# A change to a kernel

A Trainium2 kernel in raw Bass. Each change is traced through the code before it is run; then its result is given, and at the end why.

## The inputs

From the reference program:

~~~python
kernel_name = 'mk_gnn_resnorm_d2_gnn_r8_f12e94'
~~~

The reference program's inputs, by name, type and shape:

~~~text
x: float32 [12500, 256]
src: int32 [200000]
dst: int32 [200000]
L0_gnn_W1: float32 [256, 256]
L0_gnn_att_src1: float32 [1, 4, 64]
L0_gnn_att_dst1: float32 [1, 4, 64]
L0_gnn_b1: float32 [256]
L0_gnn_W2: float32 [256, 256]
L0_gnn_att_src2: float32 [1, 4, 64]
L0_gnn_att_dst2: float32 [1, 4, 64]
L0_gnn_b2: float32 [256]
L1_gnn_W_lin: float32 [256, 256]
L1_gnn_b_lin: float32 [256]
L1_gnn_W_gat: float32 [256, 256]
L1_gnn_attn_l: float32 [8, 32]
L1_gnn_attn_r: float32 [8, 32]
L1_gnn_gat_bias: float32 [256]
~~~

## The kernel

This version passes the check below. Parts that the changes do not touch are left out, as marked.

~~~python
import concourse.bass as bass
from concourse import mybir
from contextlib import ExitStack
F32 = mybir.dt.float32
BF16 = mybir.dt.bfloat16
I32 = mybir.dt.int32
ALU = mybir.AluOpType
ACT = mybir.ActivationFunctionType
AX = mybir.AxisListType
ENG = mybir.EngineType
P = 128
N_NODES = 12500
N_EDGES = 200000
D = 256
G = 16
TILES = -(-N_EDGES // (P * G)) * G
WINDOWS = TILES // G
BLOCKS = -(-N_NODES // P)
NODES_PAD = BLOCKS * P
EDGES_PAD = TILES * P
SG = -(-TILES // P)
ROWS = SG * P
EXTRAS = 3
SLOTS = G + EXTRAS
ACC_W = D + 8
ADS_W = 24
MASKS = 4
BUFS = 3
REGIONS = 4
BANK = 512
AT_LAST, AT_CODE, AT_SRC, COL_W = SLOTS, SLOTS + G, SLOTS + 2 * G, SLOTS + 3 * G
KINDS = 3
BACK, PASS_W = 2 * G, KINDS * G
REGION_ROW, AD_ROW, WINDOW_ROW = 0, 32, 64
W_FLAG, W_AD, W_TILE, W_OWN, WIN = 4, 5, 8, 11, 16
FAR = 32768.0
TABLES_AT = 45
BIG = 1e30
SLOPE = 0.2
OUT_SLOPE = 0.01
EPS = 1e-5
def build_program(nc, t):
    top = ExitStack()
    def sbuf(stack, name, shape, dtype):
        return stack.enter_context(nc.sbuf_tensor(name, shape, dtype))
    def psum(stack, name, shape, dtype=F32):
        return stack.enter_context(nc.psum_tensor(name, shape, dtype))
    def sem(name):
        return top.enter_context(nc.semaphore(name))
    table = [nc.dram_tensor(f"table{L}", (NODES_PAD, D + H), F32).ap() for L, H in enumerate((4, 4, 8))]
    resid_dram = nc.dram_tensor("resid", (NODES_PAD, D), F32).ap()
    rel_dram = nc.dram_tensor("rel_rows", (ROWS // G, SLOTS * P), BF16).ap()
    mask_dram = nc.dram_tensor("mask_rows", (ROWS, MASKS * P), BF16).ap()
    col_dram = nc.dram_tensor("edge_cols", (P, WINDOWS * COL_W), F32).ap()
    pass_dram = nc.dram_tensor("pass_rows", (ROWS // G, PASS_W), BF16).ap()
    win_dram = nc.dram_tensor("window_rows", (WINDOWS, WIN), I32).ap()
# ... lines 57 to 67 left out
    def link_on(engine, s, start=0):
        n = [start]
        def link(ins):
            n[0] += 1
            ins.then_inc(s, 1)
            engine.wait_ge(s, n[0])
        link.n = n
        return link
# ... lines 76 to 79 left out
    def tile_tables(ph):
        o = 0
        def scratch(n):
            nonlocal o
            o += n
            assert o <= BLOCKS * ACC_W
            return acc[:, o - n:o]
# ... lines 87 to 96 left out
        first, last = (edges[:, :, k, :].bitcast(F32) for k in (1, 2))
        ones_t = sbuf(ph, "ones_t", [P, 1], F32)
        own = sbuf(ph, "own_first", [P, 2, SG], I32)
# ... lines 100 to 120 left out
        def start(sp):
            sp.dma_start(win_in[:], t["window_ends"]).then_inc(s_ends, 16)
            sp.dma_start(ends, t["tile_ends"].to_broadcast([P, 3 * TILES])).then_inc(s_ends, 16)
            sp.dma_start(own[:, 1, :], t["tile_base"]).then_inc(s_rows, 16)
            sp.dma_start(edges.rearrange("p j k e -> p (j k e)"), t["edge_rows"]).then_inc(s_rows, 16)
            sp.dma_start(dst_c, t["edge_cols"][:, 0:TILES]).then_inc(s_cols, 16)
            sp.dma_start(next_c, t["edge_cols"][:, TILES:2 * TILES]).then_inc(s_cols, 16)
            sp.dma_start(src_c, t["edge_cols"][:, 2 * TILES:]).then_inc(s_cols, 16)
        def on_pool(pool):
# ... lines 130 to 151 left out
            pool.wait_ge(s_words, 1)
            pool.dma_start(win_dram[:], win_i[0:WINDOWS, :]).then_inc(s_win, 16)
            pool.wait_ge(s_win, 32)
            pool.dma_start(off_row[WINDOW_ROW:WINDOW_ROW + 1, :], win_dram[:].rearrange("(o w) c -> o (w c)", o=1)
                           ).then_inc(s_p0o, 16)
            pool.wait_ge(s_relx, 1)
            pool.dma_start(rel_dram[0:WINDOWS, G * P:], relxb[0:WINDOWS, :]).then_inc(s_p0o, 16)
            pool.wait_ge(s_rowsout, 1)
            pool.dma_start(mask_dram[:].rearrange("(j p) m -> p j m", p=P),
# ... lines 161 to 250 left out
        def extra_columns(pe):
            pe.wait_ge(s_relx, 1)
            for e in range(EXTRAS):
                ins = nc.tensor.transpose(ps_c[:, e * P:(e + 1) * P], relx[:, e, :], ident[:])
            ins.then_inc(s_turnx, 1)
# ... lines 256 to 258 left out
    HEADS = (4, 4, 8)
    LOOPED = (True, True, False)
    NODE_STAGES = ("w", "prep", "fold", "prep_pe", "prep_act", "chain", "chain_p", "loop_term", "v1", "v2", "v3", "value",
                   "stats", "mean", "root", "rinv", "shift", "node", "turned", "xT", "mm", "row", "att", "resid")
    DEPTH = {"node": 8, "value": 14, "looprow": 3, "loopterm": 4, "resrow": 5, "xT": 3, "row": 5, "resid": 5}
# ... lines 264 to 267 left out
    def clear_semaphores():
        with nc.Block() as block:
            @block.gpsimd
            def _(pool):
                for x in [*per_layer, *s.values(), *s_node, *s_loop, *s_res, *s_row, *s_out, *s_rst]:
                    pool.sem_clear(x)
    def node_phase(before, after):
        tag = f"n{0 if before is None else before + 1}_"
        HB = None if before is None else HEADS[before]
        HA = None if after is None else HEADS[after]
# ... lines 278 to 280 left out
        with ExitStack() as ph, nc.Block() as block:
# ... lines 282 to 304 left out
            if after is not None:
                WA = D + 2 * HA
# ... lines 307 to 327 left out
            def buf(kind, b):
                return kind[b % len(kind)]
            def free(engine, s_reader, b, kind):
                if b >= len(kind):
                    engine.wait_ge(s_reader, b - len(kind) + 1)
            def heads(ap, b, H):
                return ap.rearrange("p (h c) -> p h c", h=H)
            def over(f3, b, H):
                return f3[:, b, :].unsqueeze(2).to_broadcast([P, H, D // H])
# ... lines 337 to 357 left out
            N_CONST = 16 * ((2 if after is not None else 0) + (3 if linear else 0) + (1 if before in (0, 1, 2) else 0))
            def rows_of(b):
                return slice(b * P, (b + 1) * P)
            def load(q, b):
                if before is None:
                    free(q, s["turned"], b, node)
                    q.dma_start(buf(node, b)[:], t["x_pad"][rows_of(b), :]).then_inc(buf(s_node, b), 16)
                if looped:
                    free(q, s["loop_term"], b, looprow)
                    q.dma_start(buf(looprow, b)[:], table[before][rows_of(b), 0:D]).then_inc(buf(s_loop, b), 16)
                if normed:
                    free(q, s["loop_term"] if looped else s["value"], b, resrow)
                    src = t["x_pad"] if before == 1 else resid_dram
                    q.dma_start(buf(resrow, b)[:], src[rows_of(b), :]).then_inc(buf(s_res, b), 16)
            def moved(engine, sems, b):
                engine.wait_ge(buf(sems, b), 16 * (b // len(sems) + 1))
            def all_moved(engine, sems):
                for b in range(BLOCKS - len(sems), BLOCKS):
                    moved(engine, sems, b)
            @block.sync
            def _(sp):
                if before is None:
                    tables_start(sp)
                load_constants(sp)
                for b in range(BLOCKS):
                    load(sp, b)
            @block.scalar
            def _(act):
                if before is not None and looped:
                    act.wait_ge(s["prep"], 1)
                    nc.scalar.activation(share[:], calc[0][:], ACT.Exp)
                    nc.scalar.activation(own[:], calc[1][:], ACT.Exp).then_inc(s["prep_act"], 1)
                def root(b):
                    act.wait_ge(s["mean"], b + 1)
                    free(act, s["rinv"], b, rstd)
                    nc.scalar.activation(buf(rstd, b)[:, 0:1], buf(mv, b)[:, 1:2], ACT.Sqrt, bias=eps_col[:, 0:1]
                                         ).then_inc(s["root"], 1)
                def x_turned(b):
                    act.wait_ge(s["turned"], b + 1)
                    free(act, s["mm"], b, xT)
                    if before == 0:
                        if b == 0:
                            act.wait_ge(s["w"], N_CONST)
                        for k in range(2):
                            last = nc.scalar.activation(buf(xT, b)[:, k, :], pt[b % 2][:, k * P:(k + 1) * P], ACT.Relu,
                                                        bias=bias_col[:, k:k + 1])
                    else:
                        last = nc.scalar.copy(buf(xT, b)[:].rearrange("p k e -> p (k e)"), pt[b % 2][:, 0:D])
                    last.then_inc(s["xT"], 1)
                def table_row(b):
                    act.wait_ge(s["mm"], b + 1)
                    if b >= len(row):
                        moved(act, s_row, b - len(row))
                    free(act, s["att"], b, row)
                    nc.scalar.copy(buf(row, b)[:], buf(pm, b)[:, 0:WA]).then_inc(s["row"], 1)
                def take_attention(b):
                    act.wait_ge(s["row"], b + 1)
                    nc.scalar.copy(as3[:, b, 0:HA], buf(row, b)[:, D:D + HA])
                    nc.scalar.copy(ad3[:, b, 0:HA], buf(row, b)[:, D + HA:D + 2 * HA]).then_inc(s["att"], 1)
                def store_row(b):
                    act.wait_ge(s["row"], b + 1)
                    act.dma_start(table[after][rows_of(b), :], buf(row, b)[:, 0:D + HA]).then_inc(buf(s_row, b), 16)
                def store_resid(b):
                    act.wait_ge(s["resid"], b + 1)
                    act.dma_start(resid_dram[rows_of(b), :], buf(resid, b)[:]).then_inc(buf(s_rst, b), 16)
                def scale(b):
                    act.wait_ge(s["shift"], b + 1)
                    if b >= len(node):
                        moved(act, s_out, b - len(node))
                    nc.scalar.activation(buf(node, b)[:], buf(value, b)[:], ACT.Identity, bias=buf(rstd, b)[:, 2:3],
                                         scale=buf(rstd, b)[:, 1:2]).then_inc(s["node"], 1)
                def store_out(b):
                    act.wait_ge(s["node"], b + 1)
                    n = min(P, N_NODES - b * P)
                    act.dma_start(t["out"][b * P:b * P + n, :], buf(node, b)[0:n, :]).then_inc(buf(s_out, b), 16)
# ... lines 433 to 486 left out
            def _(dve):
# ... lines 488 to 518 left out
                if after is not None:
                    dve.wait_ge(s["w"], N_CONST)
                    C = D // HA
# ... lines 522 to 551 left out
                def value_share(b):
                    free(dve, s["node"] if normed else s["turned"], b, value)
                    num = acc[:, b * ACC_W:b * ACC_W + D]
                    nc.vector.tensor_tensor(heads(buf(value, b)[:], b, HB), heads(num, b, HB), over(sh3, b, HB), ALU.mult
                                            ).then_inc(s["v1"], 1)
                def value_add(b):
                    v = buf(value, b)[:]
                    dve.wait_ge(s["v1"], b + 1)
                    if looped:
                        dve.wait_ge(s["loop_term"], b + 1)
                        nc.vector.tensor_tensor(v, v, buf(loopterm, b)[:], ALU.add).then_inc(s["value"], 1)
                def value_leaky(b):
                    v = buf(value, b)[:]
                    dve.wait_ge(s["v2"], b + 1)
                    nc.vector.scalar_tensor_tensor(v, v, OUT_SLOPE, v, ALU.mult, ALU.max).then_inc(s["v3"], 1)
                def statistics(b):
                    dve.wait_ge(s["value"], b + 1)
                    nc.vector.bn_stats(buf(stats, b)[:], buf(value, b)[:]).then_inc(s["stats"], 1)
                def mean(b):
                    dve.wait_ge(s["stats"], b + 1)
                    nc.vector.bn_aggr(buf(mv, b)[:], buf(stats, b)[:]).then_inc(s["mean"], 1)
                def rinv(b):
                    dve.wait_ge(s["root"], b + 1)
                    nc.vector.reciprocal(buf(rstd, b)[:, 1:2], buf(rstd, b)[:, 0:1]).then_inc(s["rinv"], 1)
                def shift(b):
                    dve.wait_ge(s["rinv"], b + 1)
                    nc.vector.scalar_tensor_tensor(buf(rstd, b)[:, 2:3], buf(mv, b)[:, 0:1], -1.0, buf(rstd, b)[:, 1:2],
                                                   ALU.mult, ALU.mult).then_inc(s["shift"], 1)
                def normalise(b):
                    dve.wait_ge(s["rinv"], b + 1)
                    free(dve, s["turned"], b, node)
                    free(dve, s["resid"], b, node)
                    nc.vector.tensor_scalar(buf(node, b)[:], buf(value, b)[:], buf(mv, b)[:, 0:1], buf(rstd, b)[:, 1:2], ALU.subtract, ALU.mult
                                            ).then_inc(s["node"], 1)
                def attention(b):
                    dve.wait_ge(s["row"], b + 1)
                    nc.vector.tensor_copy(as3[:, b, 0:HA], buf(row, b)[:, D:D + HA])
                    nc.vector.tensor_copy(ad3[:, b, 0:HA], buf(row, b)[:, D + HA:D + 2 * HA]).then_inc(s["att"], 1)
                def residual(b):
                    dve.wait_ge(s["mm"], b + 1)
                    if b >= len(resid):
                        moved(dve, s_rst, b - len(resid))
                    nc.vector.tensor_tensor(buf(resid, b)[:], buf(node, b)[:], buf(pr, b)[:, 0:D], ALU.add).then_inc(s["resid"], 1)
# ... lines 595 to 648 left out
                def turn_block(b):
                    if before is None:
                        moved(pe, s_node, b)
                    else:
                        pe.wait_ge(x_ready, b + 1)
                    if b >= 2:
                        pe.wait_ge(s["xT"], b - 1)
                    for k in range(2):
                        last = nc.tensor.transpose(pt[b % 2][:, k * P:(k + 1) * P], buf(x_now, b)[:, k * P:(k + 1) * P],
                                                   ident[:])
                    last.then_inc(s["turned"], 1)
# ... lines 660 to 681 left out
    STAGES = ("compact", "srcT", "onehotT", "onehot", "scan", "seg", "rowsum", "rowin", "carry", "colsum",
# ... lines 683 to 685 left out
    st = {n: sem("e_" + n) for n in STAGES}
# ... lines 687 to 695 left out
    def edge_phase(L):
        H = HEADS[L]
        C = D // H
        HG = H * G
        TW = D + H
        TOPS = LOOPED[L]
        MW = D + 2 * H if TOPS else TW
        W0 = L * WINDOWS
        N_LOAD = 16 * 3
        s_gat = [sem(f"e{L}_gathered{k}") for k in range(BUFS)]
        tag = f"e{L}_"
        with ExitStack() as ph, nc.Block() as block:
# ... lines 708 to 714 left out
            mask = [sbuf(ph, f"{tag}mask{k}", [P, MASKS, P], BF16) for k in range(BUFS)]
            passes = [sbuf(ph, f"{tag}pass{k}", [1, KINDS, H, G], BF16) for k in range(BUFS)]
            inf, inb, outf, outb = (sbuf(ph, tag + n, [1, H, G], F32) for n in ("inf", "inb", "outf", "outb"))
            nxt = sbuf(ph, tag + "nxt", [1, H, 1], F32)
# ... lines 719 to 735 left out
            def walk(engine, body):
                def at(w, k, turns, first=False):
                    regs = {}
                    def ago(n):
                        if n not in regs:
                            count = w + (W0 + 1 - n)
                            regs[n] = count if isinstance(w, int) else engine.snap(count)
                        return regs[n]
                    if isinstance(w, int):
                        body(w, k, turns, ago, first)
                    else:
                        body(w if engine is nc.gpsimd else engine.snap(w), k, engine.snap(turns), ago, first)
                for w in range(BUFS):
                    at(w, w, 1, first=w == 0)
                with engine.Fori(1, WINDOWS // BUFS) as i:
                    for k in range(BUFS):
                        at(i * BUFS + k, k, i + 1)
                for w in range(WINDOWS // BUFS * BUFS, WINDOWS):
                    at(w, w % BUFS, w // BUFS + 1)
            def wait(engine, s, n):
                if not (isinstance(n, int) and n <= 0):
                    engine.wait_ge(s, n)
            def wait_apart(engine, s, n):
                if not (isinstance(n, int) and n <= 0):
                    engine.wait_ge(s, n)
                    engine.sem_inc(s_apart, 1)
            def count(engine, n):
                return n if isinstance(n, int) else engine.snap(n)
            def words(engine, row, start, n, most):
                return nc.values_load_multi_w_load_instructions(
                    off_row[row:row + 1, bass.ds(start, n)], engines=[engine.engine], min_val=0, max_val=most,
                    skip_runtime_bounds_check_because="the tables clamp the block and the tile")[1]
            def far_count(engine, w):
                return 0 if isinstance(w, int) and w == 0 else (w * (3 * BLOCKS) - BLOCKS if isinstance(w, int)
                                                                else engine.snap(w * (3 * BLOCKS) - BLOCKS))
            @block.gpsimd
            def _(pool):
                def body(w, k, turns, ago, first):
                    pool.wait_ge(s_idx[k], turns * 16)
                    for g in range(G):
                        if g % 4 == 0:
                            wait_apart(pool, s_mm[g // 4], ago(BUFS))
                        pool.indirect_dma_start(rows[k][:, g, 0:TW], None, table[L],
                                                bass.IndirectOffsetOnAxis(ap=idx[k][:, g:g + 1], axis=0)
                                                ).then_inc(s_gat[k], 16)
                walk(pool, body)
            @block.sync
            def _(sp):
                sp.wait_ge(s_start, L + 1)
                def body(w, k, turns, ago, first):
                    wait_apart(sp, st["cols"], ago(BUFS))
                    sp.dma_start(loaded[k][:], col_dram[:, bass.ds(w * COL_W, COL_W)]).then_inc(s_idx[k], 16)
                    wait_apart(sp, st["settled"], ago(BUFS))
                    sp.dma_start(onehotT[k][:], rel_dram[bass.ds(w, 1), :].to_broadcast([P, SLOTS * P])).then_inc(s_ld[k], 16)
                    sp.dma_start(mask[k][0:HG, :, :].rearrange("p m e -> p (m e)"),
                                 mask_dram[bass.ds(w * G, G), :].unsqueeze(0).to_broadcast([H, G, MASKS * P])
                                 ).then_inc(s_ld[k], 16)
                    sp.dma_start(passes[k][:], pass_dram[bass.ds(w, 1), :].rearrange("o (d g) -> o d g", d=KINDS)
                                 .unsqueeze(2).to_broadcast([1, KINDS, H, G])).then_inc(s_ld[k], 16)
                walk(sp, body)
            @block.scalar
            def _(act):
                def lookup_rows(k, turns, done):
                    act.wait_ge(s_ld[k], turns * N_LOAD)
                    nc.scalar.activation(onehotT[k][:], onehotT[k][:], ACT.Square, bias=minus_pidx[:, 0:1]
                                         ).then_inc(st["square"], 1)
                    act.wait_ge(st["square"], done)
                    nc.scalar.activation(onehotT[k][:], onehotT[k][:], ACT.Relu, bias=one_col[:, 0:1], scale=-1.0
                                         ).then_inc(st["onehotT"], 1)
                def body(w, k, turns, ago, first):
                    now, past = ago(0), ago(1)
                    if first:
                        lookup_rows(k, turns, now)
                    act.wait_ge(s_gat[k], turns * (16 * G))
                    wait(act, st["srcT"], past)
                    nc.scalar.copy(srcc[:], rows[k][:, :, D:D + H].rearrange("p g h -> p h g")).then_inc(st["compact"], 1)
                    wait(act, st["settled"], ago(BUFS))
                    nc.scalar.copy(col[k][:], loaded[k][:, 0:AT_SRC]).then_inc(st["cols"], 1)
                    if not (isinstance(w, int) and w == WINDOWS - 1):
                        lookup_rows((k + 1) % BUFS, count(act, turns + (k + 1) // BUFS), count(act, now + 1))
                    act.wait_ge(st["gap"], now)
                    nc.scalar.activation(rows[k][:, :, D:D + H], gap[:], ACT.Exp).then_inc(st["erow"], 1)
                    wait(act, st["msg3"], past)
                    nc.scalar.activation(p_e, gap[:], ACT.Exp).then_inc(st["expo"], 1)
                    act.wait_ge(st["fmat"], now)
                    wait(act, st["rescaled"], past)
                    nc.scalar.activation(factor[:], p_small[:, 264:264 + H], ACT.Exp).then_inc(st["factor"], 1)
                walk(act, body)
            @block.tensor
            def _(pe):
                def extras(done):
                    wait_apart(pe, st["erow"], done)
                    wait_apart(pe, st["extras"], done)
                    for r in range(REGIONS):
                        nc.tensor.matmul(p_mm[:, r * BANK:r * BANK + MW], zeros[:, 0:P], zeros[:, 0:MW], start=True,
                                         stop=False, skip_group_check=True)
                    for e in range(EXTRAS):
                        r = (1 + e) * BANK
                        nc.tensor.matmul(p_mm[:, r:r + MW], onehot[:, G + e, :], xmsg[:, e, :], start=False, stop=True,
                                         skip_group_check=True)
                def product(g, k, region, done):
                    if g % 4 == 0:
                        pe.wait_ge(st[f"msg{g // 4}"], done)
                    ins = nc.tensor.matmul(p_mm[:, bass.ds(region, MW)], onehot[:, g, :], rows[k][:, g, :], start=False,
                                           stop=True, skip_group_check=True)
                    if g % 4 == 3:
                        ins.then_inc(s_mm[g // 4], 1)
                def lookup(k, slot, column, ad):
                    return nc.tensor.matmul(p_look[:, column], onehotT[k][:, slot * P:(slot + 1) * P],
                                            ad_parts[:, bass.ds(ad, 3 * H)], start=False, stop=True, skip_group_check=True)
                def far_blocks(older, younger, flag, count0, done):
                    per = (older is not None) + 2 * (younger is not None)
                    with pe.If(flag != 0):
                        if older is not None:
                            wait_apart(pe, st["erow"], done)
                        with pe.Fori(0, BLOCKS) as b:
                            n = pe.snap(b * per + count0)
                            if older is not None:
                                n = pe.snap(n + 1)
                                wait_apart(pe, s_turn, n)
                                for g in range(G):
                                    ins = nc.tensor.matmul(p_mm[:, 0:MW], onehot[:, g, :], rows[older][:, g, :],
                                                           start=g == 0, stop=g == G - 1)
                                ins.then_inc(s_done, 1)
                            if younger is not None:
                                n = pe.snap(n + 1)
                                wait_apart(pe, s_turn, n)
                                for g in range(G):
                                    ins = nc.tensor.transpose(p_mm[:, g * P:(g + 1) * P], onehot[:, g, :], ident[:])
                                ins.then_inc(s_done, 1)
                                n = pe.snap(n + 1)
                                wait_apart(pe, s_turn, n)
                                ad = pe.snap(b * ADS_W)
                                for g in range(G):
                                    ins = lookup(younger, g, slice(g * 3 * H, (g + 1) * 3 * H), ad)
                                ins.then_inc(s_done, 1)
                    with pe.Else():
                        pe.sem_inc(s_done, per * BLOCKS)
                def body(w, k, turns, ago, first):
                    now, past = ago(0), ago(1)
                    if not first:
                        regions = words(pe, REGION_ROW, (w - 1) * G, G, (REGIONS - 1) * BANK)
                    def products(q):
                        if not first:
                            for g in range(4 * q, 4 * q + 4):
                                product(g, (k - 1) % BUFS, regions[g], past)
                    wait_apart(pe, st["compact"], now)
                    wait_apart(pe, st["topread" if TOPS else "y2"], past)
                    nc.tensor.transpose(p_src[0:HG, 0:P], srcc[:].rearrange("p h g -> p (h g)"), ident[:]
                                        ).then_inc(st["srcT"], 1)
                    offs = words(pe, AD_ROW, w * G, G, (BLOCKS - 1) * ADS_W)
                    flag, *extra_ad = words(pe, WINDOW_ROW, w * WIN + W_FLAG, 1 + EXTRAS, (BLOCKS - 1) * ADS_W)
                    slots = words(pe, WINDOW_ROW, w * WIN + W_TILE, EXTRAS, G - 1)
                    wait_apart(pe, st["scan"], now)
                    wait_apart(pe, st["factor"], past)
                    for dst, col, o in ((0, fwd[:, P - 1:P], 0), (1, bwd[:, 0:1], P)):
                        last = nc.tensor.matmul(p_small[0:1, o:o + HG], col, ident[0:HG, 0:HG], start=True, stop=True)
                    last.then_inc(st["rowsum"], 1)
                    pe.wait_ge(st["onehotT"], now)
                    nc.tensor.matmul(p_look, zeros[:, 0:P], zeros[:, 0:3 * HG], start=True, stop=False, skip_group_check=True)
                    for g in range(G):
                        lookup(k, g, slice(g * 3 * H, (g + 1) * 3 * H), offs[g])
                    far_blocks(None if first else (k - 1) % BUFS, k, flag, far_count(pe, w), past)
                    for e in range(EXTRAS):
                        last = lookup(k, G + e, bass.ds(slots[e] * (3 * H), 3 * H), extra_ad[e])
                    last.then_inc(st["lookup"], 1)
                    wait_apart(pe, st["carry"], now)
                    for o, src in ((256, outf), (257, outb)):
                        last = nc.tensor.matmul(p_small[0:HG, o:o + 1], flat(src), ones_row[0:1, 0:1],
                                                start=True, stop=True)
                    last.then_inc(st["colsum"], 1)
                    if not first:
                        extras(past)
                    wait_apart(pe, st["top"], now)
                    nc.tensor.transpose(p_top[:, 0:HG], top[:], ident[0:HG, 0:HG]).then_inc(st["topT"], 1)
                    products(0)
                    products(1)
                    products(2)
                    wait_apart(pe, st["fdist"], now)
                    nc.tensor.matmul(p_small[:, 264:264 + H], first_row[:], fdiff[:], start=True, stop=True
                                     ).then_inc(st["fmat"], 1)
                    products(3)
                walk(pe, body)
                regions = words(pe, REGION_ROW, (WINDOWS - 1) * G, G, (REGIONS - 1) * BANK)
                flag, = words(pe, WINDOW_ROW, (WINDOWS - 1) * WIN + W_OWN, 1, 1)
                far_blocks((WINDOWS - 1) % BUFS, None, flag, far_count(pe, WINDOWS), W0 + WINDOWS)
                extras(W0 + WINDOWS)
                for g in range(G):
                    product(g, (WINDOWS - 1) % BUFS, regions[g], W0 + WINDOWS)
            @block.vector
            def _(dve):
                def adds(offs, done):
                    dve.wait_ge(s_mm[3], done)
                    dve.wait_ge(st["rescaled"], done)
                    for r, off in enumerate(offs):
                        sums = acc[:, bass.ds(off, MW)]
                        last = nc.vector.tensor_tensor(sums, sums, p_mm[:, r * BANK:r * BANK + MW], ALU.add)
                    last.then_inc(st["added"], 1)
                def rescale(off, done):
                    dve.wait_ge(st["factor"], done)
                    wait(dve, st["added"], done - 1 if isinstance(done, int) else count(dve, done - 1))
                    num = acc[:, bass.ds(off, D)].rearrange("p (h c) -> p h c", h=H)
                    nc.vector.tensor_tensor(num, num, factor[:].unsqueeze(2).to_broadcast([P, H, C]), ALU.mult)
                    den = acc[:, bass.ds(off + D, H)]
                    nc.vector.tensor_tensor(den, den, factor[:], ALU.mult).then_inc(st["rescaled"], 1)
                def one_hot(slot, n, k, column, nodes):
                    return nc.vector.tensor_tensor(
                        onehot[:, slot:slot + n, :], col[k][:, column:column + n].unsqueeze(2).to_broadcast([P, n, P]),
                        nodes.unsqueeze(1).to_broadcast([P, n, P]), ALU.is_equal)
                def message(k, q):
                    g4 = slice(4 * q, 4 * q + 4)
                    feats = rows[k][:, g4, 0:D].rearrange("p g (h c) -> p g h c", h=H)
                    return nc.vector.tensor_tensor(feats, feats, p_e[:, g4, :].unsqueeze(3).to_broadcast([P, 4, H, C]),
                                                   ALU.mult)
                def far_blocks(older, younger, flag, count0, steps0, done):
                    per = (older is not None) + 2 * (younger is not None)
                    if older is not None:
                        wait_apart(dve, st["extras"], done)
                    with dve.If(flag != 0):
                        nc.vector.tensor_copy(far_nodes, iota_d[:]).then_inc(s_step, 1)
                        if older is not None:
                            dve.wait_ge(st["rescaled"], done)
                            for q in range(4):
                                message(older, q)
                        with dve.Fori(0, BLOCKS) as b:
                            wait_apart(dve, s_step, dve.snap(b + (steps0 + 1)))
                            n = dve.snap(b * per + count0)
                            if older is not None:
                                for q in range(4):
                                    ins = one_hot(4 * q, 4, older, AT_CODE + 4 * q, far_nodes)
                                ins.then_inc(s_turn, 1)
                                n = dve.snap(n + 1)
                                wait_apart(dve, s_done, n)
                                sums = acc[:, bass.ds(b * ACC_W, MW)]
                                nc.vector.tensor_tensor(sums, sums, p_mm[:, 0:MW], ALU.add)
                            if younger is not None:
                                for q in range(4):
                                    ins = one_hot(4 * q, 4, younger, AT_CODE + 4 * q, far_nodes)
                                ins.then_inc(s_turn, 1)
                                n = dve.snap(n + 1)
                                wait_apart(dve, s_done, n)
                                nc.vector.tensor_copy(onehotT[younger][:, 0:G * P], p_mm[:]).then_inc(s_turn, 1)
                                n = dve.snap(n + 1)
                                wait_apart(dve, s_done, n)
                            nc.vector.tensor_scalar(far_nodes, far_nodes, float(P), None, ALU.add).then_inc(s_step, 1)
                        if older is not None:
                            nc.vector.memset(p_e, 1.0).then_inc(s_ones, 1)
                    with dve.Else():
                        dve.sem_inc(s_turn, per * BLOCKS)
                        dve.sem_inc(s_step, 1 + BLOCKS)
                        if older is not None:
                            dve.sem_inc(s_ones, 1)
                def extras(k, slots, done, before):
                    wait(dve, s_mm[0], before)
                    one_hot(G, EXTRAS, k, G, p_iota[:, 0:P])
                    dve.wait_ge(st["expo"], done)
                    if TOPS:
                        dve.wait_ge(st["topread"], done)
                    flat_rows = rows[k][:].rearrange("p g m -> p (g m)")
                    for e, slot in enumerate(slots):
                        feats = flat_rows[:, bass.ds(slot * MW, D)].rearrange("p (h c) -> p h c", h=H)
                        weight = p_e_flat[:, bass.ds(slot * H, H)].unsqueeze(2).to_broadcast([P, H, C])
                        nc.vector.tensor_tensor(xmsg[:, e, 0:D].rearrange("p (h c) -> p h c", h=H), feats, weight, ALU.mult)
                        last = nc.vector.tensor_copy(xmsg[:, e, D:MW], flat_rows[:, bass.ds(slot * MW + D, MW - D)])
                    last.then_inc(st["extras"], 1)
                def quarter(k, q, done, before):
                    wait(dve, s_mm[q], before)
                    ins = one_hot(4 * q, 4, k, 4 * q, p_iota[:, 0:P])
                    if q == 3:
                        ins.then_inc(st["settled"], 1)
                    if q == 0:
                        dve.wait_ge(s_ones, done)
                    message(k, q).then_inc(st[f"msg{q}"], 1)
                def body(w, k, turns, ago, first):
                    now, past = ago(0), ago(1)
                    second = isinstance(w, int) and w == 1
                    if not first:
                        off, = words(dve, WINDOW_ROW, (w - 1) * WIN, 1, (BLOCKS - 1) * ACC_W)
                        slots = words(dve, WINDOW_ROW, (w - 1) * WIN + W_TILE, EXTRAS, G - 1)
                        if not second:
                            offs = words(dve, WINDOW_ROW, (w - 2) * WIN, REGIONS, (BLOCKS - 1) * ACC_W)
                    flag, = words(dve, WINDOW_ROW, w * WIN + W_FLAG, 1, 2)
                    m = mask[k]
                    def quarters(q):
                        if not first:
                            quarter((k - 1) % BUFS, q, past, ago(2))
                    if not first:
                        extras((k - 1) % BUFS, slots, past, ago(2))
                    dve.wait_ge(s_ld[k], turns * N_LOAD)
                    dve.wait_ge(st["srcT"], now)
                    nc.vector.tensor_tensor_scan(fwd[:], m[0:HG, 0, :], p_src[0:HG, 0:P], -BIG, ALU.add, ALU.max)
                    nc.vector.tensor_tensor_scan(bwd[:, ::-1], m[0:HG, 1, ::-1], p_src[0:HG, ::-1], -BIG, ALU.add, ALU.max
                                                 ).then_inc(st["scan"], 1)
                    if not first and not second:
                        adds(offs, ago(2))
                    dve.wait_ge(st["scan"], now)
                    nc.vector.tensor_tensor(seg[:], fwd[:], bwd[:], ALU.max).then_inc(st["seg"], 1)
                    dve.wait_ge(st["cols"], now)
                    nc.vector.tensor_tensor(first_row[:], p_iota[0:1, 0:P], col[k][0:1, 0:1].to_broadcast([1, P]),
                                            ALU.is_equal)
                    if not first:
                        rescale(off, past)
                    far_blocks(None if first else (k - 1) % BUFS, k, flag, far_count(dve, w), count(dve, w * (1 + BLOCKS)), past)
                    quarters(0)
                    dve.wait_ge(st["rowsum"], now)
                    rf = p_small[0:1, 0:HG].rearrange("o (h g) -> o h g", g=G)
                    rb = p_small[0:1, P:P + HG].rearrange("o (h g) -> o h g", g=G)
                    if first:
                        nc.vector.memset(inf[:, :, 0:1], -BIG)
                    else:
                        nc.vector.tensor_copy(inf[:, :, 0:1], nxt[:])
                    nc.vector.tensor_copy(inf[:, :, 1:G], rf[:, :, 0:G - 1])
                    nc.vector.tensor_copy(tail[:], rf[:, :, G - 1:G])
                    nc.vector.tensor_copy(inb[:, :, 0:G - 1], rb[:, :, 1:G]).then_inc(st["rowin"], 1)
                    dve.wait_ge(st["rowin"], now)
                    pass_f, pass_b = (passes[k][:, d, :, :].rearrange("o h g -> o (h g)") for d in (0, 2))
                    nc.vector.tensor_tensor_scan(flat(outf), pass_f, flat(inf), -BIG, ALU.add, ALU.max)
                    nc.vector.tensor_tensor_scan(flat(outb)[:, ::-1], pass_b[:, ::-1], flat(inb)[:, ::-1], -BIG,
                                                 ALU.add, ALU.max).then_inc(st["carry"], 1)
                    quarters(1)
                    dve.wait_ge(st["carry"], now)
                    nc.vector.tensor_tensor(nxt[:], outf[:, :, G - 1:G], passes[k][:, 1, :, 0:1], ALU.add).then_inc(st["tail_sum"], 1)
                    dve.wait_ge(st["lookup"], now)
                    nc.vector.tensor_reduce(adst[:].rearrange("p g h -> p (g h)"),
# ... lines 1060 to 1067 left out
                    nc.vector.scalar_tensor_tensor(top[:], m[0:HG, 3, :], p_small[0:HG, 257:258], top[:], ALU.add, ALU.max
                                                   ).then_inc(st["top"], 1)
                    quarters(2)
                    dve.wait_ge(st["adst"], now)
                    nc.vector.tensor_tensor(l1[:], rows[k][:, :, D:D + H], adst[:], ALU.add).then_inc(st["y1"], 1)
# ... lines 1073 to 1086 left out
                    dve.wait_ge(st["l2"], now)
                    wait(dve, st["expo"], past)
                    nc.vector.tensor_tensor(gap[:], l1[:], l2[:], ALU.subtract).then_inc(st["dist"], 1)
                    dve.wait_ge(st["first_y"], now)
                    nc.vector.scalar_tensor_tensor(fl[:], fy[:], SLOPE, fy[:], ALU.mult, ALU.max).then_inc(st["first_l"], 1)
                    dve.wait_ge(st["dist"], now)
                    nc.vector.tensor_scalar(gap[:], gap[:], 0.0, None, ALU.min).then_inc(st["gap"], 1)
                    dve.wait_ge(st["first_l"], now)
                    nc.vector.tensor_tensor(fd[:], fl[:], l2[0:1, 0, :], ALU.subtract).then_inc(st["first_d"], 1)
                    dve.wait_ge(st["first_d"], now)
                    nc.vector.scalar_tensor_tensor(fdiff[:], m[0:1, 0, 0:1].to_broadcast([1, H]), -1.0, fd[:], ALU.is_ge, ALU.mult
                                                   ).then_inc(st["fdist"], 1)
                    quarters(3)
                nc.vector.memset(inb[:], -BIG)
                dve.sem_inc(s_start, 1)
                nc.vector.tensor_copy(p_iota[:, 0:P], iota_d[:]).then_inc(s_iota, 1)
                nc.vector.memset(acc[:], 0.0).then_inc(s_clear, 1)
                dve.wait_ge(s_clear, L + 1)
                dve.wait_ge(s_iota, L + 1)
                walk(dve, body)
                done, k = W0 + WINDOWS, (WINDOWS - 1) % BUFS
                adds(words(dve, WINDOW_ROW, (WINDOWS - 2) * WIN, REGIONS, (BLOCKS - 1) * ACC_W), done - 1)
                offs = words(dve, WINDOW_ROW, (WINDOWS - 1) * WIN, REGIONS, (BLOCKS - 1) * ACC_W)
                slots = words(dve, WINDOW_ROW, (WINDOWS - 1) * WIN + W_TILE, EXTRAS, G - 1)
                flag, = words(dve, WINDOW_ROW, (WINDOWS - 1) * WIN + W_OWN, 1, 1)
                extras(k, slots, done, done - 1)
                rescale(offs[0], done)
                far_blocks(k, None, flag, far_count(dve, WINDOWS), WINDOWS * (1 + BLOCKS), done)
                for q in range(4):
                    quarter(k, q, done, done - 1)
                adds(offs, done)
    node_phase(None, 0)
    for L in range(3):
        edge_phase(L)
        clear_semaphores()
        node_phase(L, L + 1 if L < 2 else None)
    top.close()
def kernel(x, src, dst, L0_gnn_W1, L0_gnn_att_src1, L0_gnn_att_dst1, L0_gnn_b1, L0_gnn_W2, L0_gnn_att_src2,
           L0_gnn_att_dst2, L0_gnn_b2, L1_gnn_W_lin, L1_gnn_b_lin, L1_gnn_W_gat, L1_gnn_attn_l, L1_gnn_attn_r,
           L1_gnn_gat_bias):
    import numpy as np
    import concourse.bacc as bacc
    from concourse.bass_utils import run_bass_kernel_spmd
    def flat_row(a):
        return np.ascontiguousarray(np.asarray(a).reshape(1, -1))
    x = np.asarray(x)
    x_pad = np.zeros((NODES_PAD, D), x.dtype)
    x_pad[:N_NODES] = x
    src, dst = (np.asarray(a) for a in (src, dst))
# ... lines 1136 to 1141 left out
    def row_tiles(a):
        rows = np.full((ROWS, P), NODES_PAD - 1, a.dtype)
        rows[:TILES] = a.reshape(TILES, P)
        return rows.reshape(SG, P, 1, P).transpose(1, 0, 2, 3)
    def columns(a):
        return a.reshape(TILES, P).T
# ... lines 1148 to 1154 left out
    window_ends = np.full((P, 4), NODES_PAD - 1, dst.dtype)
    window_ends[:WINDOWS] = np.stack([window_first, window_last, np.concatenate([window_first[:1], window_first[:-1]]),
                                      np.concatenate([window_first[:1], window_last[:-1]])], axis=1)
    arrays = {
# ... lines 1159 to 1167 left out
    }
    nc = bacc.Bacc("TRN2", target_bir_lowering=False, num_devices=1)
    t = {n: nc.dram_tensor(f"in_{n}", a.shape, mybir.dt.from_np(a.dtype), kind="ExternalInput").ap()
         for n, a in arrays.items()}
    t["out"] = nc.dram_tensor("result", (N_NODES, D), F32, kind="ExternalOutput").ap()
# ... lines 1173 to 1176 left out
~~~

## The check

Each version is built for the chip and then run in the instruction-level simulator with its race detector on. The run must end, and the outputs must be finite and agree with the reference within bounds. A version can fail by a data race, a semaphore race, a deadlock, NaN or inf, wrong values, a read of memory that it has not written, or a refusal by the build. The simulator fills memory that was never written with NaN and refuses most reads of bytes that still belong to an earlier tile.

## Change 1, to the kernel above

~~~diff
--- before.py
+++ after.py
@@ -873,12 +873,19 @@
                         pe.sem_inc(s_done, per * BLOCKS)
                 def body(w, k, turns, ago, first):
                     now, past = ago(0), ago(1)
+                    apart = isinstance(w, int) and w == WINDOWS - 1
                     if not first:
                         regions = words(pe, REGION_ROW, (w - 1) * G, G, (REGIONS - 1) * BANK)
-                    def products(q):
-                        if not first:
+                    def products(q, early=False):
+                        if not first and early == apart:
                             for g in range(4 * q, 4 * q + 4):
                                 product(g, (k - 1) % BUFS, regions[g], past)
+                    if apart:
+                        own, = words(pe, WINDOW_ROW, (w - 1) * WIN + W_OWN, 1, 1)
+                        far_blocks((k - 1) % BUFS, None, own, far_count(pe, w), past)
+                        extras(past)
+                        for q in range(4):
+                            products(q, True)
                     wait_apart(pe, st["compact"], now)
                     wait_apart(pe, st["topread" if TOPS else "y2"], past)
                     nc.tensor.transpose(p_src[0:HG, 0:P], srcc[:].rearrange("p h g -> p (h g)"), ident[:]
@@ -895,7 +902,11 @@
                     nc.tensor.matmul(p_look, zeros[:, 0:P], zeros[:, 0:3 * HG], start=True, stop=False, skip_group_check=True)
                     for g in range(G):
                         lookup(k, g, slice(g * 3 * H, (g + 1) * 3 * H), offs[g])
-                    far_blocks(None if first else (k - 1) % BUFS, k, flag, far_count(pe, w), past)
+                    if apart:
+                        own, = words(pe, WINDOW_ROW, w * WIN + W_OWN, 1, 1)
+                        far_blocks(None, k, own, far_count(pe, w) + BLOCKS, past)
+                    else:
+                        far_blocks(None if first else (k - 1) % BUFS, k, flag, far_count(pe, w), past)
                     for e in range(EXTRAS):
                         last = lookup(k, G + e, bass.ds(slots[e] * (3 * H), 3 * H), extra_ad[e])
                     last.then_inc(st["lookup"], 1)
@@ -904,7 +915,7 @@
                         last = nc.tensor.matmul(p_small[0:HG, o:o + 1], flat(src), ones_row[0:1, 0:1],
                                                 start=True, stop=True)
                     last.then_inc(st["colsum"], 1)
-                    if not first:
+                    if not first and not apart:
                         extras(past)
                     wait_apart(pe, st["top"], now)
                     nc.tensor.transpose(p_top[:, 0:HG], top[:], ident[0:HG, 0:HG]).then_inc(st["topT"], 1)
@@ -1016,26 +1027,39 @@
                             offs = words(dve, WINDOW_ROW, (w - 2) * WIN, REGIONS, (BLOCKS - 1) * ACC_W)
                     flag, = words(dve, WINDOW_ROW, w * WIN + W_FLAG, 1, 2)
                     m = mask[k]
-                    def quarters(q):
-                        if not first:
+                    apart = isinstance(w, int) and w == WINDOWS - 1
+                    def quarters(q, early=False):
+                        if not first and early == apart:
                             quarter((k - 1) % BUFS, q, past, ago(2))
                     if not first:
                         extras((k - 1) % BUFS, slots, past, ago(2))
+                    if apart:
+                        adds(offs, ago(2))
+                        rescale(off, past)
+                        own, = words(dve, WINDOW_ROW, (w - 1) * WIN + W_OWN, 1, 1)
+                        far_blocks((k - 1) % BUFS, None, own, far_count(dve, w), w * (1 + BLOCKS), past)
+                        for q in range(4):
+                            quarters(q, True)
                     dve.wait_ge(s_ld[k], turns * N_LOAD)
                     dve.wait_ge(st["srcT"], now)
                     nc.vector.tensor_tensor_scan(fwd[:], m[0:HG, 0, :], p_src[0:HG, 0:P], -BIG, ALU.add, ALU.max)
                     nc.vector.tensor_tensor_scan(bwd[:, ::-1], m[0:HG, 1, ::-1], p_src[0:HG, ::-1], -BIG, ALU.add, ALU.max
                                                  ).then_inc(st["scan"], 1)
-                    if not first and not second:
+                    if not first and not second and not apart:
                         adds(offs, ago(2))
                     dve.wait_ge(st["scan"], now)
                     nc.vector.tensor_tensor(seg[:], fwd[:], bwd[:], ALU.max).then_inc(st["seg"], 1)
                     dve.wait_ge(st["cols"], now)
                     nc.vector.tensor_tensor(first_row[:], p_iota[0:1, 0:P], col[k][0:1, 0:1].to_broadcast([1, P]),
                                             ALU.is_equal)
-                    if not first:
+                    if not first and not apart:
                         rescale(off, past)
-                    far_blocks(None if first else (k - 1) % BUFS, k, flag, far_count(dve, w), count(dve, w * (1 + BLOCKS)), past)
+                    if apart:
+                        own, = words(dve, WINDOW_ROW, w * WIN + W_OWN, 1, 1)
+                        far_blocks(None, k, own, far_count(dve, w) + BLOCKS, (w + 1) * (1 + BLOCKS), past)
+                    else:
+                        far_blocks(None if first else (k - 1) % BUFS, k, flag, far_count(dve, w), count(dve, w * (1 + BLOCKS)),
+                                   past)
                     quarters(0)
                     dve.wait_ge(st["rowsum"], now)
                     rf = p_small[0:1, 0:HG].rearrange("o (h g) -> o h g", g=G)
@@ -1111,7 +1135,7 @@
                 flag, = words(dve, WINDOW_ROW, (WINDOWS - 1) * WIN + W_OWN, 1, 1)
                 extras(k, slots, done, done - 1)
                 rescale(offs[0], done)
-                far_blocks(k, None, flag, far_count(dve, WINDOWS), WINDOWS * (1 + BLOCKS), done)
+                far_blocks(k, None, flag, far_count(dve, WINDOWS), (WINDOWS + 1) * (1 + BLOCKS), done)
                 for q in range(4):
                     quarter(k, q, done, done - 1)
                 adds(offs, done)
~~~

### Trace

1. The diff, hunk by hunk.
- PE body: `apart` is defined, `products` gains `early`, and a block for `apart` is placed ahead of `compact`. That block has an own-flag load, `far_blocks` for the older window, `extras(past)` and all four product groups. It touches `p_mm` banks 0-3, `onehot`, `xmsg`, `rows[k-1]`, `s_turn`, `s_done`, `s_mm`.
- PE lookup: for `apart`, `far_blocks(None, k, own, ... + BLOCKS, past)` replaces the joint call.
- PE tail: `extras(past)` at its old place is skipped for `apart`.
- DVE body: after `extras`, the `apart` block runs `adds`, `rescale`, older `far_blocks` and four early quarters. The old places are guarded, and the far call is split as on PE.
- DVE epilogue: `steps0` becomes `(WINDOWS + 1) * (1 + BLOCKS)`.

2. Which trip is changed? `TILES` = ceil(200000/2048)*16 = 98*16 = 1568, so `WINDOWS` = 98. `walk` runs w = 0, 1, 2 as ints, then `Fori(1, 32)` gives w = 3..95, then ints 96 and 97. Only w = 97 is `apart`, with k = 1, and its older window 96 is in buffer 0. For w = 0, a middle w such as 50, and 96, `apart` is False. There `early == apart` holds for the default calls, so the old order is kept.

3. Do the far-path counters still add up? B = `BLOCKS` = ceil(12500/128) = 98.
- Window 0 contributes 2B to `s_turn` and `s_done`, and every later window 3B. At w = 97 the base is 97*3B - B.
- The older part adds B, the younger starts at base + B and adds 2B, ending at 98*3B - B. That is `far_count(WINDOWS)`.
- With a taken branch, the older part has one turn per block and the younger two, so the totals match the Else branch.
- `s_step` gets 1 + B per call: older base 97*(1+B), younger 98*(1+B), epilogue 99*(1+B). The changed epilogue constant is right.
- `s_ones` gets one increment from the older call and none from the younger, so `wait_ge(s_ones, past)` in quarter 0 is met. The counters close.

4. Are the own flags usable? Both engines load `W_OWN` = 11 of rows 96 and 97, inside `WIN` = 16. The lines that fill `win_i` are left out; the passing epilogue reads the same column of row 97. The printed lines show no failure here.

5. Can the early DVE block hang?
- `extras(0, slots, past, ago(2))` waits for `s_mm[0]` of window 95, issued in PE body 96, and `expo` of 96. The `topread` producer is left out, but this wait is unchanged.
- `adds` waits for `s_mm[3]` of 95, issued at the end of PE body 96, and for `rescaled` of 95.
- `rescale` waits for `factor` of 96. ACT issues that after `fmat` of 96, which PE issues before `products(3)` in body 96. It also waits for `added` of 95, which the line above gives.
- The four quarters wait for `s_mm[q]` of 95. None of these waits is for a count of window 97.

6. Can the early PE block hang? `extras(past)` waits for `erow` and `extras` of 96. The products wait for `msg0..3` of 96, given by the early quarters. Then `compact` of 97 needs `srcT` of 96 and the gather, and the gather needs `s_mm` of window 94. No cycle appears.

7. What protects `p_mm` when PE clears it for window 96? PE `extras` runs four matmuls, `nc.tensor.matmul(p_mm[:, r * BANK:r * BANK + MW], zeros..., start=True, ...)`, which overwrite all four regions. The regions hold window 95's sums until DVE `adds(offs, ago(2))` has read `p_mm[:, r * BANK:r * BANK + MW]` for r = 0..3.

8. In the old order, PE reached `extras(past)` only after `wait_apart(pe, st["carry"], now)`. DVE increments `carry` of the current window after `adds`, and VectorE is a strict FIFO. `scan` of the same window does not give that order, since it precedes `adds`, but `carry` does. So the `carry` wait was what placed the clear after the read.

9. In the new order at w = 97, PE executes the `REGION_ROW` load, the own-flag load, `far_blocks`, then `extras(past)`. With own = 0, `far_blocks` is only `pe.sem_inc(s_done, per * BLOCKS)`, with no wait. `extras` waits for two things:
- `erow` of 96: ACT gives it after `gap` of 96, which is in DVE body 96, before `adds` of 95 at w = 97.
- `extras` of 96: DVE gives it at the end of its own `extras`, and `adds(offs, ago(2))` is the next DVE statement after that increment.

Neither says that `adds` has been done. `added` is not waited for by PE in the printed lines of this path.

10. Could another wait imply it? The wait on `msg0` comes after `rescale`, hence after `adds`, but it stands in `product`, after the zero matmuls and the three extra matmuls. The word loads read `off_row` and order nothing against DVE. The taken far branch would wait on `s_turn`, which does not help when the flag is 0. With sorted destinations, 2048 edges at the average of 16 per node would span about 128 nodes, so own = 0 is the likely case at row 96, though the filling lines are left out.

11. The kernel's own epilogue shows the contrast. There DVE runs `adds(..., done - 1)` first and `extras(k, slots, done, done - 1)` second, so PE's wait on `extras` covers the read. The new block has the two in the opposite order.

12. How wide is the overlap? The moment `extras` reaches W0 + 97, PE may start writing banks 0-3 while DVE starts four `tensor_tensor` reads of the same banks and partitions. The Trainium skill's PSUM page says TensorE writing and VectorE reading one bank × quadrant together is an unarbitrated collision with wrong data. Even without exact overlap, the clear may precede the read and lose window 95's sums.

13. Remaining places. `onehot` slots for the early quarters are guarded by `s_mm[q]` of 95. `p_e` is rewritten by ACT for 97 only after `msg3` of 96. The younger far path writes `p_mm` transposes at w = 97 if flagged. PE queue order puts these after the products, and the DVE's next `p_mm` use is in that handshake or in the epilogue. In that taken case window 96's sums in `p_mm` would be overwritten before the epilogue `adds(..., done - 1)`, a value fault that depends on own of 97. It is met later than step 9.

14. Weighing. The counters, steps and waits are consistent, so no hang is forecast. The first fault is at w = 97 of layer 0: PE's zero matmuls into `p_mm` are unordered with the DVE reads in `adds` for window 95. The missing order holds on every schedule with own = 0, and the race detector should report it before values are compared.

Verdict before the run: it fails with a data race (chance of passing: 4 in 100).

### Result

The version failed with a data race.

~~~text
PsumBankConflict: PSUM bank conflict (core 0): DVE READ(e0_p_mm) and the earlier PE WRITE(e0_p_mm) both use PSUM bank 0, partitions 0-31, and nothing orders them: the earlier instruction is PE instruction #5223 and engine DVE is only synchronized with PE instructions through #5222.
Prior Instruction I-5994 :  PE Matmult out=[dt.float32@e0_p_mm_set:[[2048, 128], [1, 264]]] in=[dt.bfloat16@zeros_set:[[384, 1], [1, 264]], dt.bfloat16@zeros_set:[[384, 1], [1, 128]]] start_tensor_calc=True stop_tensor_calc=False tile_size=(32, 128) tile_position=(0, 0) 
Current Instruction I-8209 : DVE TensorTensor out=[dt.float32@acc_set:R[DVE_tmp_8212][[25872, 128], [1, 264]]] in=[dt.float32@acc_set:R[DVE_tmp_8212][[25872, 128], [1, 264]], dt.float32@e0_p_mm_set:[[2048, 128], [1, 264]]] op=AluOpType.add 
~~~

## Trying a fix

Steps 7 to 9 found it. PE instruction #5223, I-5994, is the zero matmul into bank 0 of `e0_p_mm`; I-8209 is the DVE `tensor_tensor` in `adds`, synchronized only through #5222. `adds` is to precede `extras`. Step 13's overwrite and the final unguarded far read need order too.

~~~diff
--- before.py
+++ after.py
@@ -825,4 +825,5 @@
             def _(pe):
                 def extras(done):
+                    wait_apart(pe, s_ones, done)
                     wait_apart(pe, st["erow"], done)
                     wait_apart(pe, st["extras"], done)
@@ -1032,8 +1033,9 @@
                         if not first and early == apart:
                             quarter((k - 1) % BUFS, q, past, ago(2))
+                    if apart:
+                        adds(offs, ago(2))
                     if not first:
                         extras((k - 1) % BUFS, slots, past, ago(2))
                     if apart:
-                        adds(offs, ago(2))
                         rescale(off, past)
                         own, = words(dve, WINDOW_ROW, (w - 1) * WIN + W_OWN, 1, 1)
@@ -1057,4 +1059,5 @@
                     if apart:
                         own, = words(dve, WINDOW_ROW, w * WIN + W_OWN, 1, 1)
+                        adds(words(dve, WINDOW_ROW, (w - 1) * WIN, REGIONS, (BLOCKS - 1) * ACC_W), past)
                         far_blocks(None, k, own, far_count(dve, w) + BLOCKS, (w + 1) * (1 + BLOCKS), past)
                     else:
@@ -1130,5 +1133,4 @@
                 walk(dve, body)
                 done, k = W0 + WINDOWS, (WINDOWS - 1) % BUFS
-                adds(words(dve, WINDOW_ROW, (WINDOWS - 2) * WIN, REGIONS, (BLOCKS - 1) * ACC_W), done - 1)
                 offs = words(dve, WINDOW_ROW, (WINDOWS - 1) * WIN, REGIONS, (BLOCKS - 1) * ACC_W)
                 slots = words(dve, WINDOW_ROW, (WINDOWS - 1) * WIN + W_TILE, EXTRAS, G - 1)
~~~

PE's wait on `extras` of window 96 now covers the reads for 95, and `s_ones` covers the last far read. The sums of 96 are added before the younger far path can overwrite `p_mm`; `added` keeps one increment per window. The early products wait for no count of window 97, so the moved `adds` should not hang. The remaining risk is a left-out use of `s_ones` or a second hidden race, which seems modest. Chance of passing: 85 in 100.

The patched version passed the check.

The run shows that the patch closes the race of window 95, but not which edit does it. `adds` ahead of `extras` orders the read before the clear. By the code the `s_ones` wait does so as well, since `rescale` waits for `added` of 95 before DVE reaches its increment of `s_ones`. The patched version was not run on a chip. The `s_ones` wait and the earlier `adds` for window 96 also guard taken far branches. Whether the run takes one depends on table contents whose filling lines are left out, so the pass does not prove those guards. In `extras` the wait also repeats order that `carry` already gives in the looped windows. At w = 97 and in the epilogue it holds PE's clear until DVE has passed its older far branch, taken or not.

## Why change 1 failed

In the kernel before the change, `wait_apart(pe, st["carry"], now)` preceded `extras(past)`, and DVE gives `carry` after `adds`. At w = 97 the new block puts `extras(past)` ahead of that wait. The wait on `extras` of window 96 that remains does not replace it, because DVE gives that increment before `adds` reads window 95's sums.

The rule is in the message and in the Trainium skill's PSUM page: TensorE writing while VectorE reads one bank and quadrant is not arbitrated. On hardware the values can be wrong through a collision, or because window 95's sums are lost if the clear comes first (not run).

The trace in hindsight. The forecast was right, by the real cause. Steps 7 to 10 decided it. Recounted: 98 windows, 98 blocks, far base 97*3B - B, step bases 97, 98 and 99 times (1 + B); all hold. Steps 4 and 10 rest on table contents whose filling lines are left out, and both say so. The result fits the path with own = 0, since a taken older branch would order PE behind `s_turn`. Step 13's second fault, transposes of window 97 over window 96's sums, is mended in the patched version by adding those sums before the younger far call. Step 13 missed one more fault on a taken branch. The older far call at w = 97 ends in a DVE read of `p_mm` that nothing orders before PE's clear; the `s_ones` wait now does. No run showed either of these two faults.

To carry over. When a block that clears a PSUM accumulator is moved ahead of its old waits, list which of them proved that the previous sums had been read. Check whether the remaining semaphore is incremented before or after that read.
